# A change to a kernel

A Trainium2 kernel in raw Bass. Each change is traced through the code before it is run; then its result is given, and at the end why.

## The inputs

From the reference program:

~~~python
kernel_name = 'mk_adj_ffn_d2_adj_r2_04e87b'
~~~

The reference program's inputs, by name, type and shape:

~~~text
x: float32 [8, 1024, 128]
adj: int32 [8, 1024, 1024]
L0_gnn_W: float32 [128, 128]
L0_gnn_a: float32 [256, 1]
L0_ffn_gamma: float32 [128]
L0_ffn_beta: float32 [128]
L0_ffn_Wr: float32 [128, 8]
L0_ffn_br: float32 [8]
L0_ffn_W1: float32 [8, 128, 256]
L0_ffn_b1: float32 [8, 256]
L0_ffn_W2: float32 [8, 256, 128]
L0_ffn_b2: float32 [8, 128]
L1_gnn_W: float32 [128, 128]
L1_gnn_a: float32 [32]
L1_ffn_Wr: float32 [128, 8]
L1_ffn_br: float32 [8]
L1_ffn_ln_g: float32 [8, 128]
L1_ffn_ln_b: float32 [8, 128]
L1_ffn_W1: float32 [8, 128, 512]
L1_ffn_b1: float32 [8, 512]
L1_ffn_W2: float32 [8, 512, 128]
L1_ffn_b2: float32 [8, 128]
~~~

## The kernel

This version passes the check below. Parts that the changes do not touch are left out, as marked.

~~~python
import concourse.bass as bass
from concourse import mybir
from contextlib import ExitStack
P = 128
B, N, D = 8, 1024, 128
NT = N // P
HALF = N // 2
EPS = 1e-5
FP32, FP32R, BF16 = mybir.dt.float32, mybir.dt.float32r, mybir.dt.bfloat16
FP8, I32, U32 = mybir.dt.float8e4, mybir.dt.int32, mybir.dt.uint32
ALU = mybir.AluOpType
ACT = mybir.ActivationFunctionType
AX = mybir.AxisListType
def wait(eng, s, v):
    if not isinstance(v, int) or v > 0:
        eng.wait_ge(s, v)
def hold(eng, *waits):
# ... lines 18 to 37 stand in the diff
ES = B * N + TB
DUMMY = 8 * ES
ROWS = DUMMY + TB
SKIP = 1 << 20
E = 8
NR = 12
EXW = 256 // P + 2 + D
def route_pipeline(step):
    for b in range(-1, B + 3):
        step(b, b - 2, b - 3, 1 <= b <= B, 0 <= b < B, b <= B - 2)
def router(nc, sb, sem, K, L, px, Wr, br, W1, b1, W2, b2, gamma, beta, RB, ex=None, padt=None, G=None):
    last = L == 1
    H = W1.shape[2]
    HB = H // P
    EX = HB + 2 + D
    x_sb, ident, tab = K["x"], K["ident"], K["tab"]
    rows_d, ex_d = K["xs_dram"], K["ex_dram"][L]
    S = lambda n: sem(f"r{L}_{n}")
    T = lambda n, s, d: sb(f"r{L}_{n}", s, d)
# ... lines 57 to 63 stand in the diff
        G = T("G", [P, 2, NB, E - 1], FP32)
    row = T("row", [P, RB, 2, NT, RW], FP32)
    stats = T("stats", [P, NT, 6], FP32)
# ... lines 67 to 77 left out
    cand = T("cand", [P, 2, NT, E], FP32)
# ... lines 79 to 89 left out
    pall = T("pall", [P, NT, E], FP32)
    pk = T("pk", [P, 2, NT, E], FP32)
    posf = T("posf", [P, 2, NT], FP32)
    pos = T("pos", [P, 2, 2, NT], U32)
    iota, iotai = T("iota", [P, E], FP32), T("iotai", [P, 16], I32)
    upper, ones = T("upper", [P, P], BF16), T("ones", [P, P], BF16)
    m512 = T("m512", [P, 16], FP32)
# ... lines 97 to 105 stand in the diff
    s_wrg, s_bw, s_brp, s_br = S("wrg"), S("bw"), S("brp"), S("br")
    s_st, s_mv, s_v, s_vr, s_pwi, s_rs, s_nb = S("st"), S("mv"), S("v"), S("vr"), S("pwi"), S("rs"), S("nb")
    s_xl, s_dup, s_xp0, s_XTf, s_lg, s_lgr, s_lgu = S("xl"), S("dup"), S("xp0"), S("XTf"), S("lg"), S("lgr"), S("lgu")
    s_r, s_dif, s_e, s_oh, s_pp, s_pf = S("r"), S("dif"), S("e"), S("oh"), S("pp"), S("pf")
    s_meta, s_pos, s_t, s_tab, s_pad = S("meta"), S("pos"), S("t"), S("tab"), S("pad")
    s_sc = [S(f"sc{i}") for i in range(RB)]
    class R:
        pass
    def sp_setup(sp):
        sp.dma_start(wr[:, :], Wr).then_inc(s_w, 16)
        sp.dma_start(brb[:, :], br.rearrange("(o e) -> o e", o=1).to_broadcast([P, E])).then_inc(s_w, 16)
        with nc.allow_non_contiguous_dma(reason="small"):
            if not last:
                sp.dma_start(gam[:, :], gamma.rearrange("(d o) -> d o", o=1)).then_inc(s_w, 16)
                sp.dma_start(bet[:, :], beta.rearrange("(d o) -> d o", o=1)).then_inc(s_w, 16)
            for k in range(HB):
                sp.dma_start(ex[:, :, k:k + 1], b1.rearrange("e (k p) -> p e k", p=P)[:, :, k:k + 1]).then_inc(s_ex, 16)
            for v, col in ((gamma, HB), (beta, HB + 1)):
                if last:
                    sp.dma_start(ex[:, :, col:col + 1], v.rearrange("e (d o) -> d e o", o=1)).then_inc(s_ex, 16)
# ... lines 126 to 128 left out
    def sp_params(sp):
        sp.wait_ge(s_ex, 16 * (HB + 3))
        sp.dma_start(ex_d.rearrange("e p w -> p e w"), ex[:, :, :]).then_inc(s_exd, 16)
    def sp_pads(sp):
        sp.wait_ge(s_kd, 1)
        sp.dma_start(rows_d[DUMMY:DUMMY + TB, :].rearrange("(p r) w -> p r w", r=4), padt[:, :, :]).then_inc(s_pad, 16)
        sp.wait_ge(s_tab, 1)
        for e in range(E):
            first = sp.value_load(runi[0:1, e:e + 1], min_val=0, max_val=DUMMY)
            sp.dma_start(rows_d[bass.ds(first, TB), :].rearrange("(p r) w -> p r w", r=4), padt[:, :, :]).then_inc(s_pad, 16)
        for i in range(RB):
            sp.wait_ge(s_sc[i], len(range(i, B, RB)) * 2 * NT * 16)
        sp.wait_ge(s_exd, 16)
        sp.wait_ge(s_pad, (E + 1) * 16)
    def pool_setup(pool):
# ... lines 144 to 157 left out
    def pool_roots(pool, c):
        pool.wait_ge(s_pwi, c + 1)
        wait(pool, s_lgu, c - 1)
        pool.tensor_tensor(pwo[:, c % 2, :, :], pwi[:, :, :], pwc[:, :, :], ALU.pow).then_inc(s_rs, 1)
    def pool_gate(pool, c):
        pool.wait_ge(s_dif, c + 1)
        pool.tensor_tensor(wgt[:, 1, :], base_e[:, :], wgt[:, 0, :], ALU.pow).then_inc(s_e, 1)
    def pool_scatter(pool, c, k):
        pool.wait_ge(s_pos, c + 1)
        pool.wait_ge(s_meta, 3 * c + 3)
        if k:
            pool.wait_ge(s_dup, c + 1)
        for t in range(NT):
            pool.indirect_dma_start(rows_d, bass.IndirectOffsetOnAxis(ap=pos[:, c % 2, k, t:t + 1], axis=0),
                                    row[:, c % RB, k, t, :], None, bounds_check=ROWS - 1, oob_is_err=False).then_inc(s_sc[c % RB], 16)
    def dve_setup(dve):
# ... lines 174 to 190 left out
    def dve_biases(dve):
        if not last:
            dve.wait_ge(s_brp, 1)
            dve.tensor_tensor(brb[:, :], brb[:, :], px[1][:, 0:E], ALU.add).then_inc(s_br, 1)
            dve.wait_ge(s_br, 1)
    def dve_statistics(dve, c):
# ... lines 197 to 212 left out
    def dve_shift(dve, c):
        dve.wait_ge(s_rs, c + 1)
        wait(dve, s_xl, 2 * (c - 1))
        dve.scalar_tensor_tensor(nb[:, c % 2, :], mv[:, :, 0], -1.0, pwo[:, c % 2, 0, :], ALU.mult, ALU.mult).then_inc(s_nb, 1)
    def dve_choose(dve, c):
# ... lines 218 to 250 left out
    def dve_place(dve, c):
# ... lines 252 to 274 left out
    def dve_table(dve):
# ... lines 276 to 308 left out
    def pe_setup(pe):
        if not last:
            pe.wait_ge(s_bw, 1)
            pe.matmul(px[1][:, 0:E], betw[:, :], wr[:, :], start=True, stop=True).then_inc(s_brp, 1)
        pe.wait_ge(s_wrg, 1)
        pe.wait_ge(s_c, 11)
    def pe_transpose(pe, c, g):
# ... lines 316 to 325 left out
    def pe_logits(pe, c):
        pe.wait_ge(s_XTf, c * 2 + 2)
        for t in range(NT):
            ins = pe.matmul(lgp[:, t, :], XTf[:, t * P:(t + 1) * P], wrg[:, :], start=True, stop=True)
        ins.then_inc(s_lg, 1)
    def pe_prefix(pe, c):
        pe.wait_ge(s_oh, 2 * c + 2)
        pe.matmul(px[1][:, 0:(NT + 1) * E], upper[:, :], ohb[:, :, :], start=True, stop=False)
        for t in range(NT):
            ins = pe.matmul(px[1][:, (t + 1) * E:(NT + 1) * E], ones[:, :], ohb[:, t, :].unsqueeze(1).to_broadcast([P, NT - t, E]), start=False, stop=(t == NT - 1))
        ins.then_inc(s_pp, 1)
    def act_normalise(act, c):
        q, v = c % RB, c % 2
        act.wait_ge(s_nb, c + 1)
        wait(act, s_sc[q], 256 * (c // RB))
        for t in range(NT):
            ins = act.activation(row[:, q, 0, t, 0:D], x_sb[:, c * NT + t, :], ACT.Identity, scale=pwo[:, v, 0, t:t + 1], bias=nb[:, v, t:t + 1])
            if t % 4 == 3:
                ins.then_inc(s_xl, 1)
    def act_copy(act, c):
        q = c % RB
        act.wait_ge(s_xl, c * 2 + 2)
        act.activation(row[:, q, 1, :, 0:D], row[:, q, 0, :, 0:D], ACT.Copy).then_inc(s_dup, 1)
    def act_evacuate(act, c, g):
        act.wait_ge(s_xp0, c * 2 + g + 1)
        wait(act, s_lg, c)
        act.activation(XTf[:, g * 512:(g + 1) * 512], px[g][:, :], ACT.Copy).then_inc(s_XTf, 1)
    def act_logits(act, c):
        act.wait_ge(s_lg, c + 1)
        wait(act, s_lgu, c)
        act.activation(lgr[:, :, :], lgp[:, :, :], ACT.Copy).then_inc(s_lgr, 1)
    def act_prefix(act, c):
        act.wait_ge(s_pp, c + 1)
        wait(act, s_t, 5 * (c - 1) + 4)
        act.activation(pfs[:, :, :], pfx[:, :, :], ACT.Copy).then_inc(s_pf, 1)
    R.sp_setup, R.sp_params, R.sp_pads = sp_setup, sp_params, sp_pads
    R.pool_setup, R.pool_roots, R.pool_gate, R.pool_scatter = pool_setup, pool_roots, pool_gate, pool_scatter
# ... lines 363 to 424 stand in the diff
    EX = HB + 2 + D
    NM = NB * HB
    AHEAD, SKEW, GS, XB, WB, YB, TR = 2, 2, 4, 8, 5, 3, 3
    last = L == 1
    x_sb, ident, tab = K["x"], K["ident"], K["tab"]
    rows_d, y_d, ex_d = K["xs_dram"], K["y_dram"], K["ex_dram"][L]
    S = lambda n: sem(f"f{L}_{n}")
    T = lambda n, s, d: sb(f"f{L}_{n}", s, d)
    w1 = T("w1", [P, WB, H], FP32)
    w2 = T("w2", [P, WB, HB, D], FP32)
    ex = T("ex", [P, WB, EX], FP32)
# ... lines 436 to 453 left out
    with nc.Block() as block:
        @block.sync
        def _(sp):
# ... lines 457 to 482 left out
        def _(pool):
            for i in range(NB):
                pool.wait_ge(s_ysc, i + 1)
                for r in range(4):
                    pool.indirect_dma_start(y_d.rearrange("n k d -> (n k) d"), bass.IndirectOffsetOnAxis(ap=Xb[:, i % XB, r, D:D + 1].bitcast(U32), axis=0),
                                            ys[:, i % YB, r, :], None, bounds_check=2 * B * N - 1, oob_is_err=False).then_inc(s_ys[i % YB], 16)
        @block.vector
        def _(dve):
# ... lines 491 to 515 left out
            for b in range(B):
                dve.wait_ge(s_yl[b % 2], 16 * (b // 2 + 1))
                xb = x_sb[:, b * NT:(b + 1) * NT, :]
# ... lines 519 to 522 left out
        def _(pe):
# ... lines 524 to 557 left out
        def _(act):
            def split_x(i):
                act.wait_ge(s_xp, i + 1)
                act.wait_ge(s_W[i % WB], 48 * (i // WB + 1))
                scale, bias = ex[:, i % WB, HB:HB + 1], ex[:, i % WB, HB + 1:HB + 2]
# ... lines 563 to 582 left out
def phase_gat0(nc, sb, pb, sem, K, x_dram, adj, W, a, layer):
    x_sb, mask_dram = K["x"], K["mask_dram"]
# ... lines 585 to 589 left out
    xT = sb("xT", [P, N], FP32)
# ... lines 591 to 598 left out
    dmax = sb("dmax", [P, 2], FP32)
    diag = sb("diag", [P, P], FP32)
    ndmax = sb("ndmax", [P, 1], FP32)
    F = sb("F", [P, 2, NT], FP32)
    Wext = sb("Wext", [P, D + 2], FP32)
# ... lines 604 to 609 left out
    rden = sb("rden", [P, NT], FP32)
# ... lines 611 to 613 left out
    ident, identb = K["ident"], K["identb"]
# ... lines 615 to 620 left out
    CE = D + 2
    scratch = raw[:, :, :].rearrange("p t j -> p (t j)").bitcast(FP32)
    R = router(nc, sb, sem, K, 0, sbc, *layer, RB=2,
               ex=att[:, :, :, :].rearrange("p s t d -> p (s t d)")[:, 0:E * EXW].rearrange("p (e w) -> p e w", w=EXW),
# ... lines 625 to 635 left out
    s_sbc, s_u, s_F = sem("g0_sbc"), sem("g0_u"), sem("g0_F")
    s_dm, s_dg, s_mx, s_dM, s_nd = sem("g0_dm"), sem("g0_dg"), sem("g0_mx"), sem("g0_dM"), sem("g0_nd")
# ... lines 638 to 644 left out
    with nc.Block() as block:
# ... lines 646 to 658 left out
            def step(b):
                if b < B - 2:
                    load(b + 2)
                if b == -1:
                    R.sp_params(sp)
                for hf in range(2):
                    sp.wait_ge(s_mask, (b + 1) * NT + 4 * (hf + 1))
                    sp.dma_start(mask_dram[bass.ds(b + 1, 1), :, :, hf * (HALF // 4):(hf + 1) * (HALF // 4)].rearrange("o p j i -> (o p) j i"),
                                 mask1[:, hf, :, :].bitcast(I32)).then_inc(s_mst[hf], 16)
# ... lines 668 to 678 left out
            def deviation(c):
                pool.wait_ge(s_var, c + 1)
                pool.tensor_tensor(rstd[:, :, :], mv[:, :, 1:2], powc[:, :, :], ALU.pow).then_inc(s_rstd, 1)
# ... lines 682 to 734 left out
            def largest(c):
                dve.wait_ge(s_V, c * 3 + 3)
                dve.reduce_max(dmax[:, 0:1], dcol[:, :], AX.X).then_inc(s_dm, 1)
                dve.wait_ge(s_dm, c + 1)
                dve.tensor_scalar(diag[:, :], ident[:, :], dmax[:, 0:1], None, ALU.mult).then_inc(s_dg, 1)
            def collect_largest(c):
                dve.wait_ge(s_mx, c + 1)
                dve.reduce_max(dmax[:, 1:2], misc[:, 2 * P:3 * P], AX.X).then_inc(s_dM, 1)
                dve.wait_ge(s_dM, c + 1)
                dve.tensor_scalar(ndmax[:, :], dmax[:, 1:2], -1.0, None, ALU.mult).then_inc(s_nd, 1)
# ... lines 745 to 826 left out
        def _(pe):
# ... lines 828 to 883 left out
            def step(b, r, q, done, work, prepare):
# ... lines 885 to 912 left out
        def _(act):
# ... lines 914 to 946 left out
            def scale(b, s, g):
# ... lines 948 to 956 left out
            def step(b, r, q, done, work, prepare):
                s = b % 2
                for t in range(NT):
# ... lines 960 to 971 left out
                    if t == 2 and 0 <= r < B:
                        act.wait_ge(R.s_k, 2)
                        R.act_normalise(act, r)
                    if t == 4 and 0 <= r < B:
                        R.act_evacuate(act, r, 0)
                        R.act_evacuate(act, r, 1)
                        R.act_copy(act, r)
                    if t == 4 and done:
                        act.wait_ge(s_neg, b)
                        act.activation(neg[:, :, :], neg[:, :, :], ACT.Exp).then_inc(s_e, 1)
                    if t == 5 and 0 <= r < B:
                        R.act_logits(act, r)
                    if t == 6 and prepare:
                        factors(b + 1, 1 - s)
                    if t == 6 and work:
                        scale(b, s, 0)
# ... lines 988 to 1007 stand in the diff
    stats = T("stats", [P, NT, 6], FP32)
    mv = T("mv", [P, NT, 2], FP32)
    rstd = T("rstd", [P, NT], FP32)
# ... lines 1011 to 1056 stand in the diff
        eng.wait_ge(s_prod, b * 3 + 2)
        eng.tensor_tensor(t2[:, :, :, :], t2[:, :, :, :], eb(1), ALU.mult).then_inc(s_prod, 1)
        eng.wait_ge(s_prod, b * 3 + 3)
# ... lines 1060 to 1088 stand in the diff
                if prepare:
                    if work:
                        sp.wait_ge(s_near, b * NH + 1)
# ... lines 1092 to 1136 stand in the diff
            for k in range(2):
                dve.tensor_tensor(wtmp[:, k, :].rearrange("p (h d) -> p h d", d=HD), Wext[:, 0:D].rearrange("p (h d) -> p h d", d=HD),
                                  ab[:, k * HD:(k + 1) * HD].unsqueeze(1).to_broadcast([P, NH, HD]), ALU.mult).then_inc(s_ws, 1)
# ... lines 1140 to 1145 stand in the diff
                    for t in range(NT):
                        ins = dve.bn_stats(stats[:, t, :], xt(t))
                    ins.then_inc(s_st, 1)
                    hold(dve, (s_st, c + 1))
# ... lines 1150 to 1153 left out
                    dve.tensor_scalar(mv[:, :, 1], mv[:, :, 1], EPS, None, ALU.add).then_inc(s_var, 1)
                if n == NORM:
                    dve.wait_ge(s_rstd, c + 1)
                    wait(dve, s_xp, c * 2)
                    for t in range(NT):
                        ins = dve.tensor_scalar(xl[:, t, :], xt(t), mv[:, t, 0:1], rstd[:, t:t + 1], ALU.subtract, ALU.mult)
                        if t % 4 == 3:
                            ins.then_inc(s_xl, 1)
            def prepare_at(c, f, n):
                e1, e2 = hV[:, :, D:D + NH], hV[:, :, D + NH:CE]
                if n in EVAC_H:
                    g = EVAC_H.index(n)
# ... lines 1166 to 1179 stand in the diff
                    dve.tensor_tensor(zz[:, 1, :, :], e1, mx, ALU.add).then_inc(s_zd, 1)
                    dve.wait_ge(s_zd, c * 3 + 1)
                    dve.tensor_scalar(zz[:, 2, :, :], zz[:, 1, :, :], ALPHA, None, ALU.mult).then_inc(s_zd, 1)
                    dve.wait_ge(s_zd, c * 3 + 2)
                    dve.tensor_tensor(zz[:, 3, :, :], zz[:, 1, :, :], zz[:, 2, :, :], ALU.max).then_inc(s_zd, 1)
                    dve.wait_ge(s_zd, c * 3 + 3)
                    for k in range(2):
# ... lines 1187 to 1194 stand in the diff
                                          fk.to_broadcast([P, NT, NH, HD]), ALU.mult).then_inc(s_gv, 1)
# ... lines 1196 to 1205 stand in the diff
                dve.wait_ge(s_cmp, k + 1)
# ... lines 1207 to 1213 stand in the diff
                dve.wait_ge(s_bp, k + 1)
                for g in range(2):
# ... lines 1216 to 1225 stand in the diff
                    if prepare:
                        prepare_at(b + 1, 1 - s, 2 * h)
                    if work:
                        keep_neighbours(b, s, h)
                        if h:
# ... lines 1231 to 1252 stand in the diff
                    if g == 0:
                        wait(pe, s_hV, c * 3)
                    pe.wait_ge(s_xl, c * 2 + g + 1)
                    wait(pe, s_xT, c * 2 + g)
                    for t in range(4):
                        ins = pe.transpose(misc[:, t * P:(t + 1) * P], xl[:, g * 4 + t, :], ident[:, :])
# ... lines 1259 to 1268 stand in the diff
                    if g == 0:
                        pe.wait_ge(s_xT, c * 2 + 2)
                    wait(pe, s_hV, c * 3 + g)
# ... lines 1272 to 1281 stand in the diff
                        if h == 0:
                            hold(pe, (s_G, b + 1), (s_mid, b + 1))
# ... lines 1284 to 1290 stand in the diff
                        prepare_at(b + 1, 1 - s, 2 * h)
                    if more(b):
                        transpose_at(b + 2, 2 * h)
                    if work:
                        hold(pe, (s_Af, k))
                        for j in range(NT):
                            ins = pe.matmul(ap[:, 0:NH * 3 * C], mask[:, s, j, h * P:(h + 1) * P], G[:, s, j, :, :, C:2 * C], start=(j == 0), stop=(j == NT - 1))
# ... lines 1298 to 1314 stand in the diff
                    g = EVAC_XT.index(n)
                    act.wait_ge(s_xp, c * 2 + g + 1)
                    wait(act, s_e1p, (c - 1) * 2)
                    act.activation(xT[:, f, g * 512:(g + 1) * 512], misc[:, :], ACT.Copy).then_inc(s_xT, 1)
# ... lines 1319 to 1327 stand in the diff
                    wait(act, s_gv, c * 2)
                    act.activation(FF[:, 0, :, :], zz[:, 0, :, :], ACT.Exp, bias=K["lift"][:, :]).then_inc(s_F, 1)
                    act.activation(FF[:, 1, :, :], zz[:, 0, :, :], ACT.Exp, bias=K["lift"][:, :], scale=ALPHA).then_inc(s_F, 1)
                    act.wait_ge(s_z, c * 2 + 2)
                    wait(act, s_sum, c - 1)
                    for k in range(2):
                        act.activation(EE[:, f, k, :, :], zz[:, 1 + k, :, :], ACT.Exp).then_inc(s_E, 1)
                if n == HIGH:
                    act.wait_ge(s_g32, c * 2 + 2)
# ... lines 1337 to 1358 stand in the diff
        sem = lambda n: outer.enter_context(nc.semaphore(n))
        keep = lambda n, s, d: outer.enter_context(nc.sbuf_tensor(n, s, d))
        K = dict(x=keep("x_sb", [P, B * NT, D], FP32), mask_dram=nc.dram_tensor("mask_dram", (B, P, NT, N // 4), I32, kind="Internal").ap(),
                 ident=keep("ident", [P, P], FP32), identb=keep("identb", [P, P], BF16), lift=keep("lift", [P, 1], FP32))
        K["rows_dram"] = nc.dram_tensor("rows_dram", (B, 8, N), FP32, kind="Internal").ap()
        K["xs_dram"] = nc.dram_tensor("xs_dram", (ROWS, RW), FP32, kind="Internal").ap()
        K["y_dram"] = nc.dram_tensor("y_dram", (B * N, 2, D), FP32, kind="Internal").ap()
        K["ex_dram"] = [nc.dram_tensor(f"ex{L}_dram", (E, P, H // P + 2 + D), FP32, kind="Internal").ap() for L, H in ((0, 256), (1, 512))]
        K["tab"] = keep("tab", [P, 2, NB], I32)
        K["out"] = out.rearrange("b (t p) d -> p (b t) d", p=P)
        K["rmax"] = bass.bass_isa.ReduceOp.max
        s_c = sem("consts")
        with nc.Block() as block:
            @block.gpsimd
            def _(pool):
                pool.memset(K["ident"][:, :], 0.0).then_inc(s_c, 1)
                pool.memset(K["identb"][:, :], 0.0).then_inc(s_c, 1)
                pool.memset(K["lift"][:, :], 40.0).then_inc(s_c, 1)
                pool.wait_ge(s_c, 3)
                for m in (K["ident"], K["identb"]):
                    pool.affine_select(out=m[:, :], in_=m[:, :], compare_op=ALU.not_equal, fill=1.0,
                                       base=0, pattern=[[-1, P]], channel_multiplier=1).then_inc(s_c, 1)
                pool.wait_ge(s_c, 5)
        def phase(f, *args):
            with ExitStack() as ctx:
                sb = lambda n, s, d: ctx.enter_context(nc.sbuf_tensor(n, s, d))
                pb = lambda n, s, d: ctx.enter_context(nc.psum_tensor(n, s, d))
# ... lines 1386 to 1389 left out
                f(nc, sb, pb, own_sem, K, *args)
                nc.clear_and_free_semaphores(own)
                nc.all_engine_barrier()
# ... lines 1393 to 1400 stand in the diff
    import concourse.bacc as _bacc
    from concourse import mybir as _mybir
    from concourse.bass_utils import run_bass_kernel_spmd as _run
    nc = _bacc.Bacc("TRN2", target_bir_lowering=False, num_devices=1)
    arrays, args = {}, {}
    for name in inputs:
        v = _np.ascontiguousarray(inputs[name])
        arrays[f"in_{name}"] = v
        args[name] = nc.dram_tensor(f"in_{name}", v.shape, _mybir.dt.from_np(v.dtype), kind="ExternalInput").ap()
# ... lines 1410 to 1413 left out
~~~

## The check

Each version is built for the chip and then run in the instruction-level simulator with its race detector on. The run must end, and the outputs must be finite and agree with the reference within bounds. A version can fail by a data race, a semaphore race, a deadlock, NaN or inf, wrong values, a read of memory that it has not written, or a refusal by the build. The simulator fills memory that was never written with NaN and refuses most reads of bytes that still belong to an earlier tile.

## Change 1, to the kernel above

~~~diff
--- before.py
+++ after.py
@@ -18,20 +18,6 @@
     for s, v in waits:
         wait(eng, s, v)
     eng.nop(nofuse=True)
-def over_batches(eng, batch):
-    batch(0)
-    with eng.Fori(1, B) as b:
-        batch(b)
-def software_pipeline(eng, step):
-    step(-1, 1, False, False, True)
-    step(0, 0, False, True, True)
-    with eng.Fori(0, (B - 4) // 2) as k:
-        step(k * 2 + 1, 1, True, True, True)
-        step(k * 2 + 2, 0, True, True, True)
-    step(B - 3, 1, True, True, True)
-    step(B - 2, 0, True, True, True)
-    step(B - 1, 1, True, True, False)
-    step(B, 0, True, False, False)
 RW = 144
 TB = 512
 NB = B * N * 2 // TB + 7
@@ -57,7 +43,7 @@
     wr, wrg = T("wr", [P, E], FP32), T("wrg", [P, E], FP32)
     brb = T("brb", [P, E], FP32)
     gam, bet = T("gam", [P, 1], FP32), T("bet", [P, 1], FP32)
-    betw = T("betw", [P, P], FP32)
+    betw = None if last else T("betw", [P, P], FP32)
     if ex is None:
         ex = T("ex", [P, E, EX], FP32)
         padt = T("padt", [P, 4, RW], FP32)
@@ -97,9 +83,9 @@
     tri = T("tri", [P, E, E], FP32)
     blk, blki = T("blk", [P, NB], FP32), T("blki", [P, NB], I32)
     cnt, nbk, cbi = T("cnt", [P, E], FP32), T("nbk", [P, E], FP32), T("cbi", [P, E], FP32)
-    over = T("over", [P, E, 16], FP32)
-    cum = T("cum", [P, E, E], FP32)
-    tb = T("tb", [P, 3, NB], FP32)
+    over = pk[:, :, :, :].rearrange("p k t e -> p (k t e)").rearrange("p (e m) -> p e m", m=16)
+    cum = pall[:, :, :]
+    tb = cand[:, :, :, :].rearrange("p k t e -> p (k t e)")[:, 0:3 * NB].rearrange("p (k n) -> p k n", n=NB)
     lgp = px[0][:, 0:NT * E].rearrange("p (t e) -> p t e", e=E)
     pfx = px[1][:, 0:(NT + 1) * E].rearrange("p (t e) -> p t e", e=E)
     s_w, s_ex, s_exd, s_c, s_k, s_kd = S("w"), S("ex"), S("exd"), S("c"), S("k"), S("kd")
@@ -363,62 +349,8 @@
     R.dve_setup, R.dve_biases, R.dve_statistics, R.dve_shift, R.dve_choose, R.dve_place, R.dve_table = dve_setup, dve_biases, dve_statistics, dve_shift, dve_choose, dve_place, dve_table
     R.pe_setup, R.pe_transpose, R.pe_logits, R.pe_prefix = pe_setup, pe_transpose, pe_logits, pe_prefix
     R.act_normalise, R.act_copy, R.act_evacuate, R.act_logits, R.act_prefix = act_normalise, act_copy, act_evacuate, act_logits, act_prefix
-    R.s_k, R.s_br, R.s_lgr, R.s_exd = s_k, s_br, s_lgr, s_exd
+    R.s_k, R.s_br, R.s_lgr, R.s_exd, R.s_pf = s_k, s_br, s_lgr, s_exd, s_pf
     return R
-def phase_route(nc, sb, pb, sem, K, L, Wr, br, W1, b1, W2, b2, gamma, beta):
-    px = [pb(f"r{L}_px{i}", [P, 512], FP32) for i in range(2)]
-    R = router(nc, sb, sem, K, L, px, Wr, br, W1, b1, W2, b2, gamma, beta, 3)
-    with nc.Block() as block:
-        @block.sync
-        def _(sp):
-            R.sp_setup(sp)
-            R.sp_params(sp)
-            R.sp_pads(sp)
-        @block.gpsimd
-        def _(pool):
-            R.pool_setup(pool)
-            R.pool_roots(pool, 0)
-            for c in range(B):
-                if c + 1 < B:
-                    R.pool_roots(pool, c + 1)
-                if c:
-                    R.pool_scatter(pool, c - 1, 0)
-                    R.pool_scatter(pool, c - 1, 1)
-                R.pool_gate(pool, c)
-            R.pool_scatter(pool, B - 1, 0)
-            R.pool_scatter(pool, B - 1, 1)
-        @block.vector
-        def _(dve):
-            R.dve_setup(dve)
-            R.dve_biases(dve)
-            R.dve_statistics(dve, 0)
-            R.dve_shift(dve, 0)
-            for c in range(B):
-                if c + 1 < B:
-                    R.dve_statistics(dve, c + 1)
-                R.dve_choose(dve, c)
-                if c + 1 < B:
-                    R.dve_shift(dve, c + 1)
-                R.dve_place(dve, c)
-            R.dve_table(dve)
-        @block.tensor
-        def _(pe):
-            R.pe_setup(pe)
-            for c in range(B):
-                R.pe_transpose(pe, c, 0)
-                R.pe_transpose(pe, c, 1)
-                R.pe_logits(pe, c)
-                R.pe_prefix(pe, c)
-        @block.scalar
-        def _(act):
-            act.wait_ge(R.s_k, 2)
-            for c in range(B):
-                R.act_normalise(act, c)
-                R.act_evacuate(act, c, 0)
-                R.act_evacuate(act, c, 1)
-                R.act_copy(act, c)
-                R.act_logits(act, c)
-                R.act_prefix(act, c)
 def phase_blocks(nc, sb, pb, sem, K, L, Wr, br, W1, b1, W2, b2, gamma, beta):
     H = W1.shape[2]
     HB = H // P
@@ -988,20 +920,21 @@
                 if prepare:
                     total(b + 1, 1 - s)
             route_pipeline(step)
-def phase_gat1(nc, sb, pb, sem, K, W, a):
+def phase_gat1(nc, sb, pb, sem, K, W, a, layer):
     NH, HD, ALPHA = 8, D // 8, 0.2
     C = HD + 1
     ONE = 0x38383838
     STEEP = 1e20
-    BY_DVE = (3, 2) * (NH // 2)
+    BY_DVE = (2, 2) * (NH // 2)
+    E2, E1R = slice(0, NH), slice(32, 32 + NH)
     x_sb, ident = K["x"], K["ident"]
     mask_dram = K["mask_dram"]
     S = lambda n: sem(f"g1_{n}")
     T = lambda n, s, d: sb(f"g1_{n}", s, d)
     mask = T("mask", [P, 2, NT, N], FP8)
-    near = T("near", [P, 4, NT, N], FP8)
-    s_row = T("s_row", [P, 4, N], FP32)
-    e1T = T("e1T", [NH, N], FP32)
+    near = T("near", [P, 3, NT, N], FP8)
+    s_row = T("s_row", [P, 3, N], FP32)
+    e1T = T("e1T", [32 + NH, N], FP32)
     rows_dram = K["rows_dram"]
     xl = T("xl", [P, NT, D], FP32)
     xT = T("xT", [P, 2, N], FP32)
@@ -1011,46 +944,53 @@
     powc = T("powc", [P, NT], FP32)
     Wext = T("Wext", [P, D + 2 * NH], FP32)
     ab = T("ab", [P, 2 * HD], FP32)
-    wtmp = T("wtmp", [P, 2, D], FP32)
+    We = T("We", [P, 32 + NH], FP32)
+    ones8 = T("ones8", [NH, P], FP32)
+    largest2 = T("largest2", [NH, 1], FP32)
+    diag2 = T("diag2", [NH, NH], FP32)
     hV = T("hV", [P, NT, D + 2 * NH], FP32)
     nd = T("nd", [P, 2, NT, NH], FP32)
     steep = T("steep", [P, 2, NT, NH], FP32)
-    dpm = T("dpm", [P, NH], FP32)
-    dmax = T("dmax", [P, NH], FP32)
     zz = T("zz", [P, 4, NT, NH], FP32)
+    wtmp = zz[:, :, :, :].rearrange("p k t h -> p (k t h)").rearrange("p (k d) -> p k d", d=D)
     FF = T("FF", [P, 2, NT, NH], FP32)
     EE = T("EE", [P, 2, 2, NT, NH], FP32)
     g32 = T("g32", [P, NT, NH, 2 * C], FP32)
-    rem = T("rem", [P, NT, NH, 2 * C], FP32)
     G = T("G", [P, 2, NT, NH, 3, 2 * C], BF16)
     Af = T("Af", [P, 2, NT, NH, C], FP32)
     Bf = T("Bf", [P, 2, NT, NH, 2 * C], FP32)
     t1 = T("t1", [P, NT, NH, C], FP32)
     t2 = T("t2", [P, NT, NH, C], FP32)
     rden = T("rden", [P, NT, NH, 1], FP32)
-    onx = T("onx", [P, NT, NH, HD], FP32)
     misc = pb("g1_misc", [P, 512], FP32)
-    e1_ps = [pb(f"g1_e1_ps{i}", [NH, 512], FP32) for i in range(2)]
+    e1_ps = pb("g1_e1_ps", [P, 2, 512], FP32)
     ap = pb("g1_ap", [P, 512], FP32)
     bp = [pb(f"g1_bp{i}", [P, 2, 512], FP32) for i in range(2)]
     HG = [(0, 3), (3, 3), (6, 2)]
     CE = D + 2 * NH
+    MX = ap[:, NH * 3 * C:NH * 3 * C + NH]
+    early = G[:, :, :, :, :, :].rearrange("p s t h k c -> p (s t h k c)").bitcast(FP32)
+    late = Bf[:, :, :, :, :].rearrange("p s t h c -> p (s t h c)")
+    EX = layer[2].shape[2] // P + 2 + D
+    R = router(nc, sb, sem, K, 1, [e1_ps[:, 0, :], e1_ps[:, 1, :]], *layer, RB=2,
+               ex=early[:, 0:E * EX].rearrange("p (e w) -> p e w", w=EX),
+               padt=late[:, 0:4 * RW].rearrange("p (r w) -> p r w", w=RW),
+               G=late[:, N:N + 2 * NB * (E - 1)].rearrange("p (k n e) -> p k n e", k=2, e=E - 1))
     s_c, s_w, s_ws, s_mask = S("c"), S("w"), S("ws"), S("mask")
     s_st, s_m, s_var, s_rstd, s_xl, s_xp, s_xT, s_hp, s_hV = (S(n) for n in "st m var rstd xl xp xT hp hV".split())
-    s_dpm, s_dM, s_nd, s_zf, s_zd, s_z, s_F, s_E = (S(n) for n in "dpm dM nd zf zd z F E".split())
+    s_lo, s_dg, s_mx, s_nd, s_zf, s_zd, s_z, s_F, s_E, s_we = (S(n) for n in "lo dg mx nd zf zd z F E we".split())
     s_gv, s_g32, s_hi, s_rem, s_mid, s_G = (S(n) for n in "gv g32 hi rem mid G".split())
-    s_row_ready = [S(f"row{i}") for i in range(4)]
+    s_row_ready = [S(f"row{i}") for i in range(3)]
     s_e1p, s_e1, s_e1st, s_cmp, s_cmpA, s_near, s_bp, s_Bf, s_ap, s_Af = (S(n) for n in "e1p e1 e1st cmp cmpA near bp Bf ap Af".split())
     s_prod, s_sum, s_rden, s_on, s_x = (S(n) for n in "prod sum rden on x".split())
-    E1, EVAC_E1 = 1, 5
+    E1, LARGEST, EVAC_E1 = 1, 4, 5
     STATS, NORM, TRANSPOSE, EVAC_XT, PROJECT, EVAC_H, MAXIMUM, EXPONENTS, FACTORS, SCALED, HIGH, MIDDLE = \
         0, 4, (6, 8), (11, 13), (0, 2, 4), (3, 5, 7), 7, 8, 9, 9, 13, 15
     def combine(eng, b, s):
         eng.wait_ge(s_Bf, (b + 1) * 2 * NH)
         eng.wait_ge(s_Af, (b + 1) * NT)
         eng.wait_ge(s_E, (b + 1) * 2)
-        if isinstance(b, int):
-            eng.wait_ge(s_on, b)
+        wait(eng, s_x, b)
         eb = lambda k: EE[:, s, k, :, :].unsqueeze(3).to_broadcast([P, NT, NH, C])
         eng.tensor_tensor(t1[:, :, :, :], Bf[:, s, :, :, 0:C], eb(0), ALU.mult).then_inc(s_prod, 1)
         eng.tensor_tensor(t2[:, :, :, :], Af[:, s, :, :, :], Bf[:, s, :, :, C:2 * C], ALU.subtract).then_inc(s_prod, 1)
@@ -1060,29 +1000,30 @@
         eng.tensor_tensor(t1[:, :, :, :], t1[:, :, :, :], t2[:, :, :, :], ALU.add).then_inc(s_sum, 1)
     def add(eng, b):
         eng.wait_ge(s_rden, b + 1)
-        if isinstance(b, int):
-            eng.wait_ge(s_x, b)
-        eng.tensor_tensor(onx[:, :, :, :], t1[:, :, :, 0:HD], rden[:, :, :, :].to_broadcast([P, NT, NH, HD]), ALU.mult).then_inc(s_on, 1)
+        onx = t2[:, :, :, 0:HD]
+        eng.tensor_tensor(onx, t1[:, :, :, 0:HD], rden[:, :, :, :].to_broadcast([P, NT, NH, HD]), ALU.mult).then_inc(s_on, 1)
         eng.wait_ge(s_on, b + 1)
-        xb = x_sb[:, bass.ds(b * NT, NT), :].rearrange("p t d -> p (t d)")
-        eng.tensor_tensor(xb, xb, onx[:, :, :, :].rearrange("p t h d -> p (t h d)"), ALU.add).then_inc(s_x, 1)
+        xb = x_sb[:, b * NT:(b + 1) * NT, :].rearrange("p t (h d) -> p t h d", d=HD)
+        eng.tensor_tensor(xb, xb, onx, ALU.add).then_inc(s_x, 1)
     def ends(b):
-        return isinstance(b, int) and b == B
+        return b == B
     def more(b):
-        return not (isinstance(b, int) and b >= B - 2)
+        return b < B - 2
     with nc.Block() as block:
         @block.sync
         def _(sp):
             sp.dma_start(Wext[:, 0:D], W).then_inc(s_w, 16)
             sp.dma_start(ab[:, :], a.rearrange("(o e) -> o e", o=1).to_broadcast([P, 2 * HD])).then_inc(s_w, 16)
+            R.sp_setup(sp)
             def load_row(b, h):
                 k = b * NH + h
                 if h == 0:
                     sp.wait_ge(s_e1st, (b + 1) * 16)
-                wait(sp, s_cmp, k - 3)
-                wait(sp, s_cmpA, k - 3)
-                sp.dma_start(s_row[:, h % 4, :], rows_dram[bass.ds(b, 1), h, :].to_broadcast([P, N])).then_inc(s_row_ready[h % 4], 16)
-            def step(b, s, done, work, prepare):
+                wait(sp, s_cmp, k - 2)
+                wait(sp, s_cmpA, k - 2)
+                sp.dma_start(s_row[:, k % 3, :], rows_dram[bass.ds(b, 1), h, :].to_broadcast([P, N])).then_inc(s_row_ready[k % 3], 16)
+            def step(b, r, q, done, work, prepare):
+                s = b % 2
                 if work:
                     for h in range(4):
                         load_row(b, h)
@@ -1092,45 +1033,55 @@
                     wait(sp, s_ap, b * NT)
                     sp.dma_start(mask[:, 1 - s, :, :].bitcast(I32),
                                  mask_dram[bass.ds(b + 1, 1), :, :, :].rearrange("o p j i -> (o p) j i")).then_inc(s_mask, 16)
+                if b == -1:
+                    R.sp_params(sp)
                 if work:
                     for h in range(4, NH):
                         load_row(b, h)
                 if prepare:
-                    sp.wait_ge(s_e1, (b + 1) * 2 + 2)
-                    sp.dma_start(rows_dram[bass.ds(b + 1, 1), :, :].rearrange("o h n -> (o h) n"), e1T[:, :]).then_inc(s_e1st, 16)
-            software_pipeline(sp, step)
+                    sp.wait_ge(s_e1, b + 2)
+                    sp.dma_start(rows_dram[bass.ds(b + 1, 1), :, :].rearrange("o h n -> (o h) n"), e1T[E1R, :]).then_inc(s_e1st, 16)
+            route_pipeline(step)
+            R.sp_pads(sp)
         @block.gpsimd
         def _(pool):
             pool.memset(powc[:, :], -0.5).then_inc(s_c, 1)
-            pool.wait_ge(s_c, 1)
+            pool.memset(ones8[:, :], 1.0).then_inc(s_c, 1)
+            pool.wait_ge(s_c, 2)
             def deviation(c):
                 pool.wait_ge(s_var, c + 1)
                 pool.tensor_tensor(rstd[:, :], mv[:, :, 1], powc[:, :], ALU.pow).then_inc(s_rstd, 1)
-            def largest(c):
-                hold(pool, (s_dpm, c + 1))
-                pool.partition_all_reduce(dmax[:, :], dpm[:, :], P, K["rmax"]).then_inc(s_dM, 1)
             def split(c, f):
                 pool.wait_ge(s_hi, c + 1)
                 pool.wait_ge(s_gv, c * 2 + 2)
                 pool.wait_ge(s_g32, c * 2 + 2)
-                pool.tensor_tensor(rem[:, :, :, :], g32[:, :, :, :], G[:, f, :, :, 0, :], ALU.subtract).then_inc(s_rem, 1)
+                pool.tensor_tensor(g32[:, :, :, :], g32[:, :, :, :], G[:, f, :, :, 0, :], ALU.subtract).then_inc(s_rem, 1)
                 pool.wait_ge(s_mid, c + 1)
                 pool.wait_ge(s_rem, c + 1)
-                pool.tensor_tensor(G[:, f, :, :, 2, :], rem[:, :, :, :], G[:, f, :, :, 1, :], ALU.subtract).then_inc(s_G, 1)
-            def step(b, s, done, work, prepare):
-                if isinstance(b, int) and b == -1:
+                pool.tensor_tensor(G[:, f, :, :, 2, :], g32[:, :, :, :], G[:, f, :, :, 1, :], ALU.subtract).then_inc(s_G, 1)
+            def step(b, r, q, done, work, prepare):
+                s = b % 2
+                if b == -1:
                     deviation(0)
+                if b < B - 2:
+                    deviation(b + 2)
+                if b == -1:
+                    R.pool_setup(pool)
+                if 0 <= r < B:
+                    R.pool_roots(pool, r)
+                if q >= 0:
+                    R.pool_gate(pool, q)
                 if done and not ends(b):
                     combine(pool, b - 1, 1 - s)
-                if more(b):
-                    deviation(b + 2)
+                if q >= 0:
+                    R.pool_scatter(pool, q, 0)
                 if done and not ends(b):
                     add(pool, b - 1)
-                if prepare:
-                    largest(b + 1)
+                if q >= 0:
+                    R.pool_scatter(pool, q, 1)
                 if prepare:
                     split(b + 1, 1 - s)
-            software_pipeline(pool, step)
+            route_pipeline(step)
         @block.vector
         def _(dve):
             dve.wait_ge(s_w, 32)
@@ -1140,6 +1091,11 @@
             dve.wait_ge(s_ws, 2)
             for k in range(2):
                 dve.reduce_sum(Wext[:, D + k * NH:D + (k + 1) * NH], wtmp[:, k, :].rearrange("p (h d) -> p h d", d=HD), AX.X).then_inc(s_ws, 1)
+            dve.memset(We[:, :], 0.0).then_inc(s_we, 1)
+            dve.wait_ge(s_ws, 4)
+            dve.wait_ge(s_we, 1)
+            dve.tensor_copy(We[:, E2], Wext[:, D + NH:CE]).then_inc(s_we, 1)
+            dve.tensor_copy(We[:, E1R], Wext[:, D:D + NH]).then_inc(s_we, 1)
             def normalise_at(c, n):
                 xt = lambda t: x_sb[:, bass.ds(c * NT + t, 1), :].rearrange("p o d -> p (o d)")
                 if n == STATS:
@@ -1166,14 +1122,19 @@
                     t0, k = HG[g]
                     dve.wait_ge(s_hp, c * 3 + g + 1)
                     dve.tensor_copy(hV[:, t0:t0 + k, :], misc[:, 0:k * CE].rearrange("p (t c) -> p t c", c=CE)).then_inc(s_hV, 1)
+                if n == LARGEST:
+                    dve.wait_ge(s_e1p, c * 2 + 2)
+                    dve.reduce_max(largest2[:, :], e1_ps[E2, :, :].rearrange("p g n -> p (g n)"), AX.X).then_inc(s_lo, 1)
+                    dve.wait_ge(s_lo, c + 1)
+                    wait(dve, s_mx, c)
+                    dve.tensor_scalar(diag2[:, :], ident[E2, E2], largest2[:, :], None, ALU.mult).then_inc(s_dg, 1)
                 if n == MAXIMUM:
                     dve.wait_ge(s_hV, c * 3 + 3)
-                    dve.reduce_max(dpm[:, :], e2.rearrange("p t h -> p h t"), AX.X).then_inc(s_dpm, 1)
                     dve.tensor_scalar(nd[:, f, :, :], e2, -1.0, None, ALU.mult).then_inc(s_nd, 1)
                     dve.tensor_scalar(steep[:, f, :, :], e2, STEEP, None, ALU.mult).then_inc(s_nd, 1)
                 if n == EXPONENTS:
-                    dve.wait_ge(s_dM, c + 1)
-                    mx = dmax[:, :].unsqueeze(1).to_broadcast([P, NT, NH])
+                    dve.wait_ge(s_mx, c + 1)
+                    mx = MX.unsqueeze(1).to_broadcast([P, NT, NH])
                     wait(dve, s_F, c * 2)
                     wait(dve, s_E, c * 2)
                     dve.tensor_tensor(zz[:, 0, :, :], e2, mx, ALU.subtract).then_inc(s_zf, 1)
@@ -1187,8 +1148,8 @@
                         dve.tensor_tensor(zz[:, 1 + k, :, :], zz[:, 1 + k, :, :], zz[:, 3, :, :], ALU.subtract).then_inc(s_z, 1)
                 if n == SCALED:
                     dve.wait_ge(s_F, c * 2 + 2)
-                    wait(dve, s_hi, c)
-                    wait(dve, s_rem, c)
+                    wait(dve, s_mid, c)
+                    wait(dve, s_G, c)
                     for k in range(2):
                         fk = FF[:, k, :, :].unsqueeze(3)
                         dve.tensor_tensor(g32[:, :, :, k * C:k * C + HD], hV[:, :, 0:D].rearrange("p t (h d) -> p t h d", d=HD),
@@ -1196,10 +1157,10 @@
                         dve.tensor_copy(g32[:, :, :, k * C + HD:(k + 1) * C], fk).then_inc(s_g32, 1)
             def compare(b, s, h):
                 k = b * NH + h
-                dve.wait_ge(s_row_ready[h % 4], (b * 2 + h // 4 + 1) * 16)
-                hold(dve, (s_bp, k - 3))
+                dve.wait_ge(s_row_ready[k % 3], (k // 3 + 1) * 16)
+                hold(dve, (s_bp, k - 2))
                 for j in range(BY_DVE[h]):
-                    ins = dve.tensor_scalar(near[:, h % 4, j, :], s_row[:, h % 4, :], nd[:, s, j, h:h + 1], None, ALU.is_ge, saturate=False)
+                    ins = dve.tensor_scalar(near[:, k % 3, j, :], s_row[:, k % 3, :], nd[:, s, j, h:h + 1], None, ALU.is_ge, saturate=False)
                 ins.then_inc(s_cmp, 1)
             def keep_neighbours(b, s, h):
                 k = b * NH + h
@@ -1207,7 +1168,7 @@
                 dve.wait_ge(s_cmpA, k + 1)
                 if h == 0:
                     dve.wait_ge(s_mask, (b + 1) * 16)
-                nu = near[:, h % 4, :, :].bitcast(U32)
+                nu = near[:, k % 3, :, :].bitcast(U32)
                 dve.tensor_tensor(nu, nu, mask[:, s, :, :].bitcast(U32), ALU.bitwise_and).then_inc(s_near, 1)
             def sum_parts(b, s, h):
                 k = b * NH + h
@@ -1216,10 +1177,13 @@
                     dve.reduce_sum(Bf[:, s, 4 * g:4 * g + 4, h, :], bp[h % 2][:, g, 0:4 * 6 * C].rearrange("p (t s c) -> p t c s", s=3, c=2 * C), AX.X).then_inc(s_Bf, 1)
                 dve.wait_ge(s_ap, k + 1)
                 dve.reduce_sum(Af[:, s, h, :, :], ap[:, 0:NH * 3 * C].rearrange("p (h s c) -> p h c s", s=3, c=C), AX.X).then_inc(s_Af, 1)
-            def step(b, s, done, work, prepare):
-                if isinstance(b, int) and b == -1:
+            def step(b, r, q, done, work, prepare):
+                s = b % 2
+                if b == -1:
                     normalise_at(0, STATS)
                     normalise_at(0, NORM)
+                if b == 0:
+                    R.dve_setup(dve)
                 for h in range(NH):
                     if work:
                         compare(b, s, h)
@@ -1231,22 +1195,34 @@
                             sum_parts(b, s, h - 1)
                     if h == 0 and done:
                         sum_parts(b - 1, 1 - s, NH - 1)
+                    if h == 0 and 0 <= r < B:
+                        dve.wait_ge(s_x, r + 1)
+                        R.dve_statistics(dve, r)
                     if h == 1 and ends(b):
                         combine(dve, b - 1, 1 - s)
+                    if h == 1 and 0 <= r < B:
+                        R.dve_shift(dve, r)
+                    if h == 1 and q >= 0:
+                        R.dve_place(dve, q)
                     if h == 2 and done:
                         dve.wait_ge(s_sum, b)
                         dve.reciprocal(rden[:, :, :, :], t1[:, :, :, HD:C]).then_inc(s_rden, 1)
                     if h == 2 and ends(b):
                         add(dve, b - 1)
+                    if h == 6 and 0 <= r < B:
+                        R.dve_choose(dve, r)
                     if prepare:
                         prepare_at(b + 1, 1 - s, 2 * h + 1)
                     if more(b):
                         normalise_at(b + 2, 2 * h)
                         normalise_at(b + 2, 2 * h + 1)
-            software_pipeline(dve, step)
+            route_pipeline(step)
+            R.dve_table(dve)
         @block.tensor
         def _(pe):
             pe.wait_ge(s_ws, 4)
+            pe.wait_ge(s_we, 3)
+            pe.wait_ge(s_c, 2)
             def transpose_at(c, n):
                 if n in TRANSPOSE:
                     g = TRANSPOSE.index(n)
@@ -1259,10 +1235,17 @@
                     ins.then_inc(s_xp, 1)
             def prepare_at(c, f, n):
                 if n == E1:
-                    wait(pe, s_e1, c * 2)
+                    wait(pe, s_e1, c)
+                    wait(pe, s_lo, c)
+                    wait(pe, R.s_lgr, c - 3)
+                    wait(pe, R.s_pf, c - 3)
                     pe.wait_ge(s_xT, c * 2 + 2)
                     for g in range(2):
-                        pe.matmul(e1_ps[g][:, :], Wext[:, D:D + NH], xT[:, f, g * 512:(g + 1) * 512], start=True, stop=True).then_inc(s_e1p, 1)
+                        pe.matmul(e1_ps[0:32 + NH, g, :], We[:, :], xT[:, f, g * 512:(g + 1) * 512], start=True, stop=True).then_inc(s_e1p, 1)
+                if n == EVAC_E1:
+                    pe.wait_ge(s_dg, c + 1)
+                    wait(pe, s_z, 2 * c)
+                    pe.matmul(MX, ones8[:, :], diag2[:, :], start=True, stop=True).then_inc(s_mx, 1)
                 if n in PROJECT:
                     g = PROJECT.index(n)
                     t0, k = HG[g]
@@ -1272,10 +1255,13 @@
                     for t in range(k):
                         ins = pe.matmul(misc[:, t * CE:(t + 1) * CE], xT[:, f, (t0 + t) * P:(t0 + t + 1) * P], Wext[:, :], start=True, stop=True)
                     ins.then_inc(s_hp, 1)
-            def step(b, s, done, work, prepare):
-                if isinstance(b, int) and b == -1:
+            def step(b, r, q, done, work, prepare):
+                s = b % 2
+                if b == -1:
                     for n in TRANSPOSE:
                         transpose_at(0, n)
+                if b == 0:
+                    R.pe_setup(pe)
                 for h in range(NH):
                     k = b * NH + h
                     if work:
@@ -1284,7 +1270,7 @@
                         hold(pe, (s_near, k + 1), (s_Bf, 2 * k - 2))
                         for t in range(NT):
                             for j in range(NT):
-                                ins = pe.matmul(bp[h % 2][:, t // 4, (t % 4) * 6 * C:(t % 4 + 1) * 6 * C], near[:, h % 4, j, t * P:(t + 1) * P], G[:, s, j, h, :, :],
+                                ins = pe.matmul(bp[h % 2][:, t // 4, (t % 4) * 6 * C:(t % 4 + 1) * 6 * C], near[:, k % 3, j, t * P:(t + 1) * P], G[:, s, j, h, :, :],
                                                 start=(j == 0), stop=(j == NT - 1))
                         ins.then_inc(s_bp, 1)
                     if prepare:
@@ -1298,17 +1284,26 @@
                         ins.then_inc(s_ap, 1)
                     if prepare:
                         prepare_at(b + 1, 1 - s, 2 * h + 1)
-            software_pipeline(pe, step)
+                    if h == 3 and 0 <= r < B:
+                        pe.wait_ge(s_e1, min(b + 2, B))
+                        pe.wait_ge(s_lo, min(b + 2, B))
+                        R.pe_transpose(pe, r, 0)
+                        R.pe_transpose(pe, r, 1)
+                    if h == 5 and 0 <= r < B:
+                        R.pe_logits(pe, r)
+                    if h == 7 and 0 <= r < B:
+                        R.pe_prefix(pe, r)
+            route_pipeline(step)
         @block.scalar
         def _(act):
             def compare(b, s, h):
                 k = b * NH + h
-                waits = [(s_row_ready[h % 4], (b * 2 + h // 4 + 1) * 16), (s_bp, k - 3)]
+                waits = [(s_row_ready[k % 3], (k // 3 + 1) * 16), (s_bp, k - 2)]
                 if h == 0:
                     waits.append((s_nd, b * 2 + 2))
                 hold(act, *waits)
                 for j in range(BY_DVE[h], NT):
-                    ins = act.activation(near[:, h % 4, j, :], s_row[:, h % 4, :], ACT.Relu, scale=STEEP, bias=steep[:, s, j, h:h + 1], saturate=False)
+                    ins = act.activation(near[:, k % 3, j, :], s_row[:, k % 3, :], ACT.Relu, scale=STEEP, bias=steep[:, s, j, h:h + 1], saturate=False)
                 ins.then_inc(s_cmpA, 1)
             def evacuate_at(c, f, n):
                 if n in EVAC_XT:
@@ -1319,9 +1314,8 @@
             def prepare_at(c, f, n):
                 if n == EVAC_E1:
                     wait(act, s_e1st, c * 16)
-                    for g in range(2):
-                        act.wait_ge(s_e1p, c * 2 + g + 1)
-                        act.activation(e1T[:, g * 512:(g + 1) * 512], e1_ps[g][:, :], ACT.Copy).then_inc(s_e1, 1)
+                    act.wait_ge(s_e1p, c * 2 + 2)
+                    act.activation(e1T[E1R, :], e1_ps[E1R, :, :].rearrange("p g n -> p (g n)"), ACT.Copy).then_inc(s_e1, 1)
                 if n == FACTORS:
                     act.wait_ge(s_zf, c + 1)
                     wait(act, s_g32, c * 2)
@@ -1337,22 +1331,38 @@
                     act.wait_ge(s_gv, c * 2 + 2)
                     wait(act, s_bp, (c - 1) * NH)
                     wait(act, s_ap, (c - 1) * NH)
+                    if c == 0:
+                        act.wait_ge(R.s_exd, 16)
                     act.activation(G[:, f, :, :, 0, :], g32[:, :, :, :], ACT.Copy).then_inc(s_hi, 1)
                 if n == MIDDLE:
                     act.wait_ge(s_rem, c + 1)
-                    act.activation(G[:, f, :, :, 1, :], rem[:, :, :, :], ACT.Copy).then_inc(s_mid, 1)
-            def step(b, s, done, work, prepare):
-                if isinstance(b, int) and b == -1:
+                    act.activation(G[:, f, :, :, 1, :], g32[:, :, :, :], ACT.Copy).then_inc(s_mid, 1)
+            def step(b, r, q, done, work, prepare):
+                s = b % 2
+                if b == -1:
                     for n in EVAC_XT:
                         evacuate_at(0, 0, n)
+                if b == 1:
+                    act.wait_ge(R.s_k, 2)
                 for h in range(NH):
+                    if h == 0 and q >= 0:
+                        R.act_prefix(act, q)
                     if work:
                         compare(b, s, h)
                     if prepare:
                         prepare_at(b + 1, 1 - s, 2 * h + 1)
                     if more(b):
                         evacuate_at(b + 2, s, 2 * h + 1)
-            software_pipeline(act, step)
+                    if h == 1 and 0 <= r < B:
+                        R.act_normalise(act, r)
+                    if h == 3 and 0 <= r < B:
+                        R.act_copy(act, r)
+                    if h == 4 and 0 <= r < B:
+                        R.act_evacuate(act, r, 0)
+                        R.act_evacuate(act, r, 1)
+                    if h == 5 and 0 <= r < B:
+                        R.act_logits(act, r)
+            route_pipeline(step)
 def build(nc, A, out, stop=9):
     outer = ExitStack()
     with outer:
@@ -1393,8 +1403,7 @@
         layers = [[A[f"L{L}_ffn_" + n] for n in ("Wr", "br", "W1", "b1", "W2", "b2") + (("gamma", "beta"), ("ln_g", "ln_b"))[L]] for L in range(2)]
         phase(phase_gat0, A["x"], A["adj"], A["L0_gnn_W"], A["L0_gnn_a"], layers[0])
         phase(phase_blocks, 0, *layers[0])
-        phase(phase_gat1, A["L1_gnn_W"], A["L1_gnn_a"])
-        phase(phase_route, 1, *layers[1])
+        phase(phase_gat1, A["L1_gnn_W"], A["L1_gnn_a"], layers[1])
         phase(phase_blocks, 1, *layers[1])
 def kernel(**inputs):
     import numpy as _np
~~~

### Trace

1. The diff in order.
 - `over_batches` and `software_pipeline` are deleted. gat1 now uses `route_pipeline(step)` with integer b = -1..10, r = b-2, q = b-3.
 - Router: `betw` is None when last; `over`, `cum`, `tb` alias `pk`, `pall`, `cand`; `R.s_pf` is exported.
 - `phase_route` is removed and its calls move into gat1.
 - gat1 buffers: `near` and `s_row` have 3 slots; `e1T` has 40 rows; `We`, `ones8`, `largest2`, `diag2` are new; `wtmp` aliases `zz`; `rem` and `onx` are gone; `e1_ps` is one two-bank tensor; `MX` is `ap[:, 408:416]`; the router's `ex` lies in G, and `padt` and `G` lie in Bf.
 - The maximum moves from a Pool all-reduce to PE and DVE; the semaphores `s_lo`, `s_dg`, `s_mx`, `s_we` are new.
 - Engine bodies: router calls are inserted at chosen h; `build` passes the layer.

2. Alias shapes. `pk` has 2*8*8 = 128 floats and `over` needs 8*16 = 128. `pall` is 8x8, as `cum` is. `cand` has 128 and `tb` needs 3*39 = 117. `wtmp` needs 256 and `zz` has 4*8*8 = 256. `dve.wait_ge(s_ws, 4)` ends the use of `wtmp` before `zz` is first written. The body of `dve_table` is left out, so its order of use is not judged.

3. `ex` in G: 8*134 = 1072 floats, all inside slot 0 (3264 floats). Slot 0 is first written by ACT's HIGH for c = 0, behind `act.wait_ge(R.s_exd, 16)`. Pool's later part of G follows `s_mid`. Closed.

4. `padt` takes floats 0:576 and `G` takes 1024:1570 of Bf slot 0 (2176 floats). Batch 6 is the last user of slot 0. DVE waits on `s_x` for every r before `dve_table`, so that combine has finished. Where `padt` is filled is left out.

5. Three slots. For k = 3, `load_row` waits `s_cmp` and `s_cmpA` >= 1, so head 0 has been compared. `s_row_ready[0]` then expects (3//3+1)*16 = 32. Both compares hold `s_bp` >= k-2, so head k-3 has left `near`. For k = 63 the slot is 0, the count 22*16 and the `s_bp` value 61. Consistent, with one load in flight per semaphore.

6. `g32` in place of `rem`. Pool's subtraction waits `s_hi`, so ACT has finished reading. ACT's MIDDLE waits `s_rem`, Pool's second subtraction waits `s_mid`, and the next SCALED waits `s_mid` and `s_G` >= c. Closed. `onx` in `t2` is covered by `wait(eng, s_x, b)` in `combine`.

7. New matmuls. `We` is [128,40], giving e2 on partitions 0-7 and e1 on 32-39. `We` is zeroed first, and PE waits `s_we` 3. `ones8` [8,128] against `diag2` [8,8] gives each partition the eight maxima, which is what `dmax` held. DVE reads quadrant 0 and ACT quadrant 1 of `e1_ps`; the Trainium skill's PSUM page says different quadrants of one bank may be accessed together.

8. Do `e1_ps` and the router collide? At step b = 3, c = 4, E1 waits `s_lgr` and `s_pf` >= 1, which cover router batch 0 from step 2. `R.pe_transpose` waits `s_e1` and `s_lo` >= min(5, 8) = 5, so both readers of batch 4 are done. At b = 8 and 9 the value is 8, which is reached. No gap here.

9. Is there a cycle? In step b Pool runs deviation, roots, gate, combine, scatter, add, scatter, split. DVE runs statistics at h = 0, shift and place at h = 1, and the reciprocal at h = 2. The reciprocal needs `s_sum`, issued before `add`. ACT's normalise at h = 1 with RB = 2 needs the scatters of r-2 = b-4, issued in the previous step. PE's transposes at h = 3, logits at h = 5 and DVE's choose at h = 6 follow one another. The producer of `s_oh` is in left-out lines. No cycle shows in print.

10. Space. The gat1 tensors and the kept ones add to about 183 KB; `row` adds 18432 bytes. The remaining router tensors are partly left out, so the total cannot be formed.

11. `MX` shares the single bank of `ap`, which `sum_parts` reads and the Af matmuls write. Take b = 0, c = 1. PE at h = 2 issues ap(2) with `then_inc(s_ap, 1)`, then in `prepare_at(b + 1, 1 - s, 2 * h + 1)` n = 5: `pe.wait_ge(s_dg, c + 1)`, `wait(pe, s_z, 2 * c)`, and the matmul into `MX`. DVE's `sum_parts(b, s, 2)` needs only `s_bp` and `s_ap` >= 3. `s_dg` was raised before that, at n = 4 of h = 2, and `s_z` in the previous step. So PE may write columns 408:416 while DVE reduces columns 0:408 of the same bank, in all four quadrants. Nothing orders the two.

12. The other direction: EXPONENTS is n = 8, h = 4, on DVE. It reads `MX` after `dve.wait_ge(s_mx, c + 1)` alone. PE's ap(3) holds `(s_Af, k)` = 3, met by `sum_parts(2)` at h = 3. DVE then does compare(4), whose hold is `s_bp` >= k-2 = 2, and goes on to EXPONENTS without waiting for ap(3); `sum_parts(3)`, which waits `s_ap` 4, comes after it. PE does bp(3), then the eight 408-column matmuls. The read of `MX` can fall inside those writes. Is the order made elsewhere? Neither `s_row_ready`, `s_F` nor `s_E` carries ap(3). No line closes it.

13. Are values harmed byte by byte? ap(3) with start=True clears bits, not data, and columns 408:416 are named by no Af matmul. The MX matmul starts after ap(2)'s group has stopped. By bytes the result stands; by bank it does not. The PSUM page says a PE write and a VectorE read in one bank and quadrant collide even at disjoint columns, and that the guard must be by bank and quadrant.

14. Weighing. Rows, `near`, `g32`, G and `e1_ps` close on printed waits. The `MX` placement leaves two unordered PE and DVE pairs in the bank of `ap`, at every step with both work and prepare (b = 0..6). These are the first fault met. The doubt is whether the detector judges PSUM by bank or by bytes; by bytes this version would pass. The forecast is a PSUM bank conflict, reported as a data race.

Verdict before the run: it fails with a data race (chance of passing: 47 in 100).

### Result

The version failed with a data race.

~~~text
PsumBankConflict: PSUM bank conflict (core 0): DVE READ(g1_ap) and the earlier PE WRITE(g1_ap) both use PSUM bank 3, partitions 0-31, and nothing orders them: the earlier instruction is PE instruction #2399 and engine DVE is only synchronized with PE instructions through #2398.
Prior Instruction I-12769 :  PE Matmult wait:S[g1_z]>=2 out=[dt.float32@g1_ap_set+408:[[512, 128], [1, 8]]] in=[dt.float32@g1_diag2_set:[[8, 8], [1, 8]], dt.float32@g1_ones8_set:[[128, 8], [1, 128]]] start_tensor_calc=True stop_tensor_calc=True tile_size=(32, 128) tile_position=(0, 0)  update:S[g1_mx]++1
Current Instruction I-10597 : DVE TensorReduce wait:S[g1_ap]>=3 out=[dt.float32@g1_Af_set+272:[[2176, 128], [1, 136]]] in=[dt.float32@g1_ap_set:[[512, 128], [51, 8], [1, 17], [17, 3]]] op=AluOpType.add axis=AxisListType.X  update:S[g1_Af]++1
~~~

## Trying a fix

Step 11 found this pair: PE #2399 writes `g1_ap_set+408` while DVE's head-2 reduction waits only for `g1_ap` >= 3. The repair must order that pair and step 12's: `s_Af` holds back the `MX` write, and `s_ap` places its read between ap(3) and `sum_parts(3)`.

~~~diff
--- before.py
+++ after.py
@@ -1135,4 +1135,5 @@
                 if n == EXPONENTS:
                     dve.wait_ge(s_mx, c + 1)
+                    wait(dve, s_ap, (c - 1) * NH + 4)
                     mx = MX.unsqueeze(1).to_broadcast([P, NT, NH])
                     wait(dve, s_F, c * 2)
@@ -1246,4 +1247,5 @@
                     pe.wait_ge(s_dg, c + 1)
                     wait(pe, s_z, 2 * c)
+                    wait(pe, s_Af, (c - 1) * NH + 3)
                     pe.matmul(MX, ones8[:, :], diag2[:, :], start=True, stop=True).then_inc(s_mx, 1)
                 if n in PROJECT:
~~~

The `MX` matmul now follows head 2's reduction. EXPONENTS follows ap(3), and ap(4) already holds for `sum_parts(3)`, which DVE issues after EXPONENTS. No cycle appears: head 2's reduction needs neither bp(3) nor `MX`, and ap(3) needs nothing from DVE's h = 4. For c = 0 both counts are negative and skipped. ap(3) clears bits but leaves the data of `MX`. The remaining risk is a later fault in router lines left out. Chance of passing: 77 in 100.

The patched version passed the check.

The run confirms that the two waits together leave no conflict that the check finds; it tests neither wait alone, and the patched version was not run on a chip. The patch cures the fault and keeps the change whole. It gives up an overlap: PE waits at h = 2 for `sum_parts(2)` before bp(3). The `MX` matmul could instead follow `hold(pe, (s_Af, k))` at h = 3, which already waits for that count. EXPONENTS now also waits for ap(3).

## Why change 1 failed

The rule comes from the check and the Trainium skill's PSUM page alike: PE and DVE accesses to one bank and quadrant must be ordered, though their columns differ. In the starting kernel the Pool all-reduce put the maximum in SBUF. Only Af matmuls wrote this bank, guarded by `s_ap` and `s_Af`.

On a chip an overlap raises `PSUM_COLLISION`, and readers mostly get wrong data. Whether these two overlap there is not run.

The trace in hindsight. The forecast was right, and step 11 decided it by naming the pair that the message reports. One slip, in step 12: "after `dve.wait_ge(s_mx, c + 1)` alone". At c = 1 the read also follows `s_F` >= 2 and `s_E` >= 2; neither covers ap(3), as the step itself adds, so its finding stands. That second pair is not in the message; the patched version orders it with the wait on `s_ap`. The doubt of step 14, bank or bytes, is settled: the check goes by bank. Steps 2, 4, 9 and 10 left points open on left-out lines (`dve_table`, the fill of `padt`, the producer of `s_oh`, the space total); the patched version leaves all four as they were, and it passed.

To carry over. When a change puts a small matmul result into spare columns of a PSUM bank already in use, check that every access by another engine to that bank and quadrant is ordered with the new write and read, whatever the columns.
